# A change to a kernel

A Trainium2 kernel in raw Bass. Each change is traced through the code before it is run; then its result is given, and at the end why.

## The inputs

From the reference program:

~~~python
kernel_name = 'mk_recurrent_d1_jaxref_r8_341a5f'
_drawn_inputs = setup_inputs
def setup_inputs(seed: int=0):
    np.random.seed(seed)
    _w = jnp.asarray
    def _L0_attn_setup():
        import jax, jax.numpy as jnp
        import numpy as np
        import math
        B, S, DM = (1, 256, 512)
        H, HKV, HD = (32, 8, 128)
        EPS = 1e-06
        NEG_INF = -1e+30
        def _alibi_slopes(n_heads: int) -> np.ndarray:
            start = 2 ** (-2 ** (-(math.log2(n_heads) - 3)))
            return np.array([start * start ** i for i in range(n_heads)], dtype=np.float32)
        def _rmsnorm(t, w):
            tf = t.astype(jnp.float32)
            inv = jax.lax.rsqrt(jnp.mean(tf * tf, axis=-1, keepdims=True) + EPS)
            return (tf * inv * w).astype(t.dtype)
        key = jax.random.key(seed)
        ks = jax.random.split(key, 5)
        std = 0.02
        return {'x': jax.random.normal(ks[0], (B, S, DM), dtype=jnp.float32), 'Wq': jax.random.normal(ks[1], (H * HD, DM), dtype=jnp.float32) * std, 'Wk': jax.random.normal(ks[2], (HKV * HD, DM), dtype=jnp.float32) * std, 'Wv': jax.random.normal(ks[3], (HKV * HD, DM), dtype=jnp.float32) * std, 'Wo': jax.random.normal(ks[4], (H * HD, DM), dtype=jnp.float32).T * (std / math.sqrt(2 * 32)), 'q_norm_w': jnp.ones((HD,), dtype=jnp.float32), 'k_norm_w': jnp.ones((HD,), dtype=jnp.float32)}
    _L0_attn_in = _L0_attn_setup()
    def _L0_ffn_setup():
        import jax, jax.numpy as jnp
        import numpy as np
        B, S, H, I = (4, 256, 512, 1376)
        key = jax.random.key(seed)
        k0, k1, k2, k3 = jax.random.split(key, 4)
        scale = 0.02
        return {'x': jax.random.normal(k0, (B, S, H), dtype=jnp.float32), 'w_gate': jax.random.normal(k1, (I, H), dtype=jnp.float32) * scale, 'w_up': jax.random.normal(k2, (I, H), dtype=jnp.float32) * scale, 'w_down': jax.random.normal(k3, (H, I), dtype=jnp.float32) * scale}
    _L0_ffn_in = _L0_ffn_setup()
    _d = {'L0_attn_x': _L0_attn_in['x'], 'L0_attn_Wq': _L0_attn_in['Wq'], 'L0_attn_Wk': _L0_attn_in['Wk'], 'L0_attn_Wv': _L0_attn_in['Wv'], 'L0_attn_Wo': _L0_attn_in['Wo'], 'L0_attn_q_norm_w': _L0_attn_in['q_norm_w'], 'L0_attn_k_norm_w': _L0_attn_in['k_norm_w'], 'L0_ffn_w_gate': _L0_ffn_in['w_gate'], 'L0_ffn_w_up': _L0_ffn_in['w_up'], 'L0_ffn_w_down': _L0_ffn_in['w_down']}
    _x0 = _d['L0_attn_x']
    _d['L0_attn_x'] = jax.random.normal(jax.random.fold_in(jax.random.key(seed), 1), (2, 1024, 512), dtype=_x0.dtype)
    del _x0
    return _d
def setup_inputs(seed=0):
    import zlib
    import numpy as np
    out = dict(_drawn_inputs(seed))
    spreads = {'L0_attn_q_norm_w': (1.0, 0.6), 'L0_attn_k_norm_w': (1.0, 0.6)}
    factors = {'L0_attn_Wq': 8.0,
     'L0_attn_Wk': 8.0,
     'L0_attn_Wv': 8.0,
     'L0_attn_Wo': 8.0,
     'L0_ffn_w_gate': 8.0,
     'L0_ffn_w_up': 8.0,
     'L0_ffn_w_down': 8.0}
    for name, (base, spread) in spreads.items():
        noise = np.random.default_rng([zlib.crc32(name.encode()), seed]).standard_normal(out[name].shape)
        drawn = base * np.exp(spread * noise) if base else spread * noise
        out[name] = jnp.asarray(drawn.astype(out[name].dtype))
    for name, factor in factors.items():
        out[name] = (out[name] * factor).astype(out[name].dtype)
    return out
~~~

## The kernel

This version passes the check below. Parts that the changes do not touch are left out, as marked.

~~~python
from contextlib import ExitStack
import numpy as np
import concourse.bass as bass
from concourse import mybir
F32 = mybir.dt.float32
F32R = mybir.dt.float32r
I32 = mybir.dt.int32
ALU = mybir.AluOpType
ACT = mybir.ActivationFunctionType
AX = mybir.AxisListType
P = 128
B, S, D = 2, 1024, 512
TILES = S // P
DC = D // P
H, HKV = 32, 8
G = H // HKV
UNITS = HKV
INNER = 1376
# ... lines 19 to 25 stand in the diff
NW = D + KV
NGU = 2 * DC * P
NCH = NGU + D
NQK = (G + 1) * P
VBUFS = 4
GATES = 3
MASK = 2.0 ** 110
# ... lines 33 to 38 stand in the diff
TURNS = TILES * (TILES + 1) // 2
BEFORE = [TILES] + list(range(1, TILES))
RING_PER_STEP = 2
TURN_AT = [sum(BEFORE[1:i + 1]) - BEFORE[i] for i in range(TILES)] + [TURNS - TILES]
RBANKS = 3
RING = TURNS + RING_PER_STEP * TILES
RING_AT = [RING_PER_STEP - TILES]
# ... lines 46 to 53 left out
def ring_bank(r):
    return RING_BANK[r % RING]
# ... lines 56 to 61 left out
def build(nc, x, w_qkv, w_o, w_ffn, q_norm, k_norm, rel, slopes, inv_slopes, ident_in, out):
    ctx = ExitStack()
    with ctx:
        def sb(name, shape, dt=F32):
            return ctx.enter_context(nc.sbuf_tensor(name, shape, dt))
        def psum(name, shape):
            return ctx.enter_context(nc.psum_tensor(name, shape, F32))
        def sem(name):
            return ctx.enter_context(nc.semaphore(name))
        xT_hi, xT_lo = sb("xT_hi", [P, DC, S], F32R), sb("xT_lo", [P, DC, S], F32R)
        y = sb("y", [P, TILES, D])
        qkv_raw, o_raw = sb("qkv_raw", [P, DC, NW]), sb("o_raw", [P, G * D])
# ... lines 74 to 79 left out
        probs = [sb("probs0", [P, G, S - P]), sb("probs1", [P, G, S])]
# ... lines 81 to 85 left out
        v_nat = sb("v_nat", [P, VBUFS, P])
        rel_sb, ident = sb("rel_sb", [P, S]), sb("ident", [P, P])
        slope, inv_slope = sb("slope", [P, G]), sb("inv_slope", [P, G + 1])
        norm_w, wcol = sb("norm_w", [P, 2]), sb("wcol", [P, 1])
# ... lines 90 to 95 stand in the diff
        f_raw = [w_raw[:, k * NCH:(k + 1) * NCH] for k in range(2)]
        gu_hi, gu_lo = [[w[:, k * NGU:(k + 1) * NGU] for k in range(2)] for w in (kv_hi, kv_lo)]
        d_hi, d_lo = [[w[:, k, :] for k in range(2)] for w in (qT_hi, qT_lo)]
        probs0 = probs[0][:, :, :].rearrange("p g n -> p (g n)")
# ... lines 100 to 103 left out
        xn = probs[1][:, :, :].rearrange("p g n -> p (g n)").rearrange("p (t d) -> p t d", d=D)
        qkv_ps = psum("qkv_ps", [P, 2 * BANK])
        score_ps = psum("score_ps", [P, 2, BANK])
        ring_ps = psum("ring_ps", [P, RBANKS, BANK])
        out_ps = psum("out_ps", [P, BANK])
# ... lines 109 to 119 stand in the diff
        stats_done, mv_done = sem("stats_done"), sem("mv_done")
        xn_done, xT_turned, xT_high, xT_low = sem("xn_done"), sem("xT_turned"), sem("xT_high"), sem("xT_low")
        y_free, y_zero = sem("y_free"), sem("y_zero")
        w_high, w_split, o_high = sem("w_high"), sem("w_split"), sem("o_high")
        o_split = sem("o_split")
        projected, squared, summed, rq_done = sem("projected"), sem("squared"), sem("summed"), sem("rq_done")
        qk_done, v_staged, v_high, v_split = sem("qk_done"), sem("v_staged"), sem("v_high"), sem("v_split")
        scored, biased, exped = sem("scored"), sem("biased"), sem("exped")
        ring_full, ring_high, ring_lowd = sem("ring_full"), sem("ring_high"), sem("ring_lowd")
# ... lines 129 to 134 stand in the diff
        f_gu_done, f_silu_done, f_prod_done = sem("f_gu_done"), sem("f_silu_done"), sem("f_prod_done")
        f_high, f_low, f_down = sem("f_high"), sem("f_low"), sem("f_down")
        gate_done, gated, out_ready, stored = sem("gate_done"), sem("gated"), sem("out_ready"), sem("stored")
        wcol_done = sem("wcol_done")
        sp_passed = sem("sp_passed")
        block = ctx.enter_context(nc.Block())
        def units(b, body):
            for g in range(UNITS):
                body(b * UNITS + g, g == 0, g == UNITS - 1)
        def feed(body):
# ... lines 145 to 150 stand in the diff
        def _(sp):
            def alone(sem, value):
                sp.wait_ge(sem, value)
                sp.sem_inc(sp_passed, 1)
            def load_unit(g):
                sp.dma_start(qkv_raw[:, :, :].rearrange("p c n -> p (c n)"),
                             w_qkv[bass.ds(g, 1), :, :].rearrange("a p n -> p (a n)")).then_inc(qkv_in, 16)
            def load_o(g):
                sp.dma_start(o_raw[:, :], w_o[bass.ds(g, 1), :, :].rearrange("a p n -> p (a n)")).then_inc(o_in, 16)
            def load_inv(g):
                sp.dma_start(inv_slope[:, :], inv_slopes[bass.ds(g, 1), :, :].rearrange("a p n -> p (a n)")).then_inc(inv_in, 16)
            def load_slope(g):
                sp.dma_start(slope[:, :], slopes[bass.ds(g, 1), :, :].rearrange("a p n -> p (a n)")).then_inc(slope_in, 16)
# ... lines 164 to 176 stand in the diff
            sp.sem_inc(y_free, 1)
            for b in range(B):
                for g in range(UNITS - 1):
                    U = b * UNITS + g
                    alone(w_split, (U + 1) * DC)
# ... lines 182 to 226 left out
        def _(pe):
# ... lines 228 to 231 left out
            def project(U, i, acc, early):
                if not early:
                    pe.wait_ge(qk_done, tile(U, i) - 1)
                    pe.wait_ge(v_staged, tile(U, i) - 1)
                for c in range(DC):
                    if i == 0:
                        pe.wait_ge(w_split, U * DC + c + 1)
                    for xT, w in ((xT_hi, qkv_hi), (xT_hi, qkv_lo), (xT_lo, qkv_hi)):
                        a = xT[:, c, i * P:(i + 1) * P]
                        go, end = c == 0 and xT is xT_hi and w is qkv_hi, c == DC - 1 and xT is xT_lo
                        pe.matmul(acc[:, 0:BANK], a, w[:, c, 0:D], start=go, stop=end)
                        mm = pe.matmul(acc[:, BANK:BANK + KV], a, w[:, c, D:NW], start=go, stop=end)
                mm.then_inc(projected, 1)
            def turn_q(U, i, r, first, t):
                ring_free(U, r, first)
                pe.wait_ge(qk_done, t)
                for h in range(G):
                    tr = pe.transpose(ring_ps[:, ring_bank(r), h * P:(h + 1) * P], qk[i % 2][:, h * P:(h + 1) * P], ident[:, :])
                tr.then_inc(ring_full, 1)
            def turn_k(U, i, r, first):
                ring_free(U, r, first)
                pe.transpose(ring_ps[:, ring_bank(r), 0:P], qk[i % 2][:, G * P:NQK], ident[:, :]).then_inc(ring_full, 1)
            def scores(U, i, k, first):
                n = SCORE_AT[i] + k
                h, part = k // HEAD_CHUNKS[i], k % HEAD_CHUNKS[i]
                lo, hi = part * BANK, min((part + 1) * BANK, (i + 1) * P)
                if k == 0:
                    low = 1 if first and i == 0 else RING_AT[i] - 1
                    pe.wait_ge(ring_lowd, U * RING + low + 1)
# ... lines 261 to 267 stand in the diff
                r, p = RING_AT[i] + j, (i - 1) % TILES
                ring_free(U, r, first)
                for h in range(G):
                    if j == 0:
                        pe.wait_ge(divided, (U * TILES + i - 1) * G + h + 1)
                    tr = pe.transpose(ring_ps[:, ring_bank(r), h * P:(h + 1) * P],
                                      probs[p % 2][:, h, j * P:(j + 1) * P], ident[:, :])
                tr.then_inc(ring_full, 1)
            def weigh(U, i, j, turns, first):
# ... lines 277 to 282 left out
                for v, pt in ((v_hi, pT_hi), (v_hi, pT_lo), (v_lo, pT_hi)):
                    mm = pe.matmul(out_ps[:, :], v[:, j * P:(j + 1) * P], pt[:, slot, :],
# ... lines 285 to 287 left out
            def out_project(U, i, heads=range(G)):
                if heads[0] == 0:
                    pe.wait_ge(att_split, U * TILES + i - 1)
                for h in heads:
                    if i == 2 and h % 2 == 0:
                        pe.wait_ge(o_split, 2 * U + h // 2 + 1)
                    for a, w in ((attT_hi, o_hi), (attT_hi, o_lo), (attT_lo, o_hi)):
                        mm = pe.matmul(out_ps[:, :], a[:, h * P:(h + 1) * P], w[:, h * D:(h + 1) * D],
                                       start=(h == 0 and a is attT_hi and w is o_hi),
                                       stop=(h == G - 1 and a is attT_lo))
                if heads[-1] == G - 1:
                    mm.then_inc(out_proj, 1)
# ... lines 300 to 309 stand in the diff
                    return
                if first and i == 1:
                    pe.wait_ge(qk_done, tile(U, 2))
                    pe.wait_ge(v_staged, tile(U, 2))
                elif not (last and i >= TILES - 2):
# ... lines 315 to 324 left out
                for k in range(slots):
# ... lines 326 to 335 left out
                    if ahead and turns and k == turns + 1:
                        turn_q(U, (i + 1) % TILES, RING_AT[i] + BEFORE[i], first, tile(U, i + 1))
                        turn_k(U, (i + 1) % TILES, RING_AT[i] + BEFORE[i] + 1, first)
                    if 0 <= k - LAG < turns:
                        weigh(U, i, k - LAG, turns, first)
# ... lines 341 to 350 stand in the diff
                    n = b * CHUNKS + c
                    pe.wait_ge(f_gu_split, n + 1)
                    if c not in (0, 1):
                        pe.wait_ge(f_prod_done, n - 1)
                    for part, acc in ((0, gate_ps[k]), (1, up_ps[k])):
                        for d in range(DC):
                            for w, xT in ((gu_hi, xT_hi), (gu_hi, xT_lo), (gu_lo, xT_hi)):
                                at = (part * DC + d) * P
                                mm = pe.matmul(acc, w[k][:, at:at + P], xT[:, d, half * BANK:(half + 1) * BANK],
                                               start=(d == 0 and w is gu_hi and xT is xT_hi),
                                               stop=(d == DC - 1 and w is gu_lo))
                    mm.then_inc(f_gu_done, 1)
                def down(c, k):
# ... lines 364 to 370 left out
                    for t in range(HT):
                        for a, w in ((pT_hi, d_hi), (pT_hi, d_lo), (pT_lo, d_hi)):
                            mm = pe.matmul(down_ps[t], a[:, k, t * P:(t + 1) * P], w[k],
# ... lines 374 to 376 left out
                def chunk(c, k, half):
# ... lines 378 to 381 left out
                    if c == CHUNKS - 1:
                        if b + 1 < B:
                            pe.wait_ge(f_prod_done, (b + 1) * CHUNKS)
                            for t in range(HT):
                                turn_x(b + 1, t)
                        down(c, k)
                def unit(U, first, last):
# ... lines 389 to 398 stand in the diff
                    for i in range(TILES + 2 if last else TILES):
                        if i == TILES + 1:
                            gate_up(0, 0, 0)
                        step(U, i, first, last)
# ... lines 403 to 405 left out
        def _(act):
            def square(acc, t, first):
                act.wait_ge(projected, t)
                if not first:
                    act.wait_ge(summed, t - 1)
                act.activation(qk_sq, acc[:, 0:(G + 1) * P], ACT.Square).then_inc(squared, 1)
            def stage_v(acc, i, t, early):
                if not early:
                    act.wait_ge(v_split, t - VBUFS)
                act.activation(v_nat[:, i % VBUFS, :], acc[:, BANK + P:BANK + KV], ACT.Copy).then_inc(v_staged, 1)
            def high_q(U, i, r):
                act.wait_ge(ring_full, U * RING + r + 1)
                act.activation(qT_hi[:, i % 2, :], ring_ps[:, ring_bank(r), :],
                               ACT.Copy, scale=wcol[:, 0:1]).then_inc(ring_high, 1)
            def high_k(U, i, r):
                act.wait_ge(ring_full, U * RING + r + 1)
                act.activation(kT_hi[:, i * P:(i + 1) * P], ring_ps[:, ring_bank(r), 0:P], ACT.Copy).then_inc(ring_high, 1)
            def exp(U, i, h):
                act.wait_ge(biased, U * SCORES + SCORE_AT[i] + (h + 1) * HEAD_CHUNKS[i])
                row = probs[i % 2][:, h, 0:(i + 1) * P]
                act.activation(row, row, ACT.Exp, scale=-1.0, bias=low_min[:, i % 2, h, HEAD_CHUNKS[i] - 1:HEAD_CHUNKS[i]],
                               accum_out=row_sum[:, i % 2, h:h + 1]).then_inc(exped, 1)
            def high_probs(U, i, j, first):
# ... lines 429 to 432 left out
                act.activation(pT_hi[:, n % SLOTS, :], ring_ps[:, ring_bank(r), :], ACT.Copy).then_inc(ring_high, 1)
            def high_att(U, i):
                act.wait_ge(weighed, U * TURNS + (TURN_AT[i] if i <= TILES else TURNS))
                act.activation(attT_hi[:, :], out_ps[:, :], ACT.Copy).then_inc(att_high, 1)
            def high_o(U, part, used):
                if part == 0:
                    act.wait_ge(o_in, (U + 1) * 16)
                    if used:
                        act.wait_ge(out_proj, U * TILES)
# ... lines 442 to 457 stand in the diff
                    act.wait_ge(f_in[k], (b * (CHUNKS // 2) + c // 2 + 1) * 16)
                    if c == 0:
                        act.wait_ge(biased, (b + 1) * UNITS * SCORES)
                    elif c == 1:
                        act.wait_ge(weighed, (b + 1) * UNITS * TURNS)
                    else:
                        act.wait_ge(f_gu_done, n - 1)
                    act.activation(gu_hi[k], f_raw[k][:, 0:NGU], ACT.Copy).then_inc(f_gu_high, 1)
                def high_down(c, k):
                    n = b * CHUNKS + c
                    if c not in (0, 1):
                        act.wait_ge(f_down, (n - 1) * HT)
                    act.activation(d_hi[k], f_raw[k][:, NGU:NCH], ACT.Copy).then_inc(f_d_high, 1)
# ... lines 471 to 482 stand in the diff
                        stage_v(qkv_ps, 3, tile(U, 3), True)
                        return
# ... lines 485 to 494 left out
                    for k in range(slots + 1):
                        if k < turns:
                            high_probs(U, i, k, first)
                        if ahead and turns and k == turns + 1:
                            high_q(U, (i + 1) % TILES, RING_AT[i] + BEFORE[i])
                            high_k(U, (i + 1) % TILES, RING_AT[i] + BEFORE[i] + 1)
                        if 1 <= k <= chunks and k % HEAD_CHUNKS[i] == 0:
                            exp(U, i, k // HEAD_CHUNKS[i] - 1)
                        if k < 2 and i == 1 and not first:
# ... lines 504 to 510 stand in the diff
                            high_gate_up(0, 0)
                            high_down(0, 0)
                def unit(U, first, last):
# ... lines 514 to 523 stand in the diff
                        step(U, i, first, last)
                def chunk(c, k, half):
                    n = b * CHUNKS + c
# ... lines 527 to 529 left out
                    if c not in (0, 1):
                        act.wait_ge(f_down, (n - 1) * HT)
                    act.activation(pT_hi[:, k, :], f_prod[k], ACT.Copy).then_inc(f_high, 1)
# ... lines 533 to 539 left out
                    if c in (FC, CHUNKS - 1):
                        for t in range(HT):
                            m = (0 if c == FC else HT) + t
                            act.wait_ge(f_down, (b * CHUNKS + (m // HT + 1) * FC - 1) * HT + t + 1)
                            if m >= GATES:
                                act.wait_ge(gated, b * TILES + m - GATES + 1)
                            act.activation(f_gate[m % GATES], down_ps[t], ACT.Silu).then_inc(gate_done, 1)
# ... lines 547 to 549 left out
        def _(dve):
            def sum_squares(t, first):
                dve.wait_ge(squared, t)
                if not first:
# ... lines 554 to 559 stand in the diff
                dve.tensor_tensor(out=qk[i % 2].rearrange("p (g n) -> p g n", g=G + 1),
                                  in0=acc[:, 0:(G + 1) * P].rearrange("p (g n) -> p g n", g=G + 1),
                                  in1=rq[:, :].unsqueeze(2).to_broadcast([P, G + 1, P]), op=ALU.mult).then_inc(qk_done, 1)
            def low_q(U, i, r):
                dve.wait_ge(ring_high, U * RING + r + 1)
                dve.scalar_tensor_tensor(out=qT_lo[:, i % 2, :], in0=ring_ps[:, ring_bank(r), :],
                                         scalar=wcol[:, 0:1], in1=qT_hi[:, i % 2, :].bitcast(F32),
                                         op0=ALU.mult, op1=ALU.subtract).then_inc(ring_lowd, 1)
            def low_k(U, i, r):
# ... lines 569 to 575 stand in the diff
                if k == 0 and i == 0:
                    dve.wait_ge(slope_in, (U + 1) * 16)
                if part:
                    dve.wait_ge(biased, U * SCORES + n)
# ... lines 580 to 586 stand in the diff
                r, n = RING_AT[i] + j, TURN_AT[i] + j
                dve.wait_ge(ring_high, U * RING + r + 1)
                dve.tensor_tensor(out=pT_lo[:, n % SLOTS, :], in0=ring_ps[:, ring_bank(r), :],
                                  in1=pT_hi[:, n % SLOTS, :].bitcast(F32), op=ALU.subtract).then_inc(ring_lowd, 1)
            def divide(U, i):
                dve.wait_ge(exped, (U * TILES + i + 1) * G)
                dve.reciprocal(rec[:, :], row_sum[:, i % 2, :]).then_inc(rec_done, 1)
                dve.wait_ge(rec_done, U * TILES + i + 1)
                for h in range(G):
                    row = probs[i % 2][:, h, 0:(i + 1) * P]
                    dve.tensor_scalar(row, row, rec[:, h:h + 1], None, ALU.mult).then_inc(divided, 1)
# ... lines 598 to 601 left out
            def add_y(U, i, copy):
                p = (i - 2) % TILES
                dve.wait_ge(out_proj, U * TILES + i - 1)
                if copy:
# ... lines 606 to 625 stand in the diff
            dve.wait_ge(wcol_done, 1)
# ... lines 627 to 652 stand in the diff
                    if not (first and i < 2):
                        low_att(U, i)
                    if i <= TILES and not (first and i == 0):
                        divide(U - (i == 0), (i - 1) % TILES)
                    if not (last and i >= TILES - 2) and not (first and i == 1):
# ... lines 658 to 669 left out
                    for k in range(slots):
# ... lines 671 to 680 left out
                        if k == 2 and not (last and i >= TILES - 2):
                            scale_qk(qkv_ps, (i + 2) % TILES, tile(U, i + 2))
                        if ahead and turns and k == turns + 1:
                            low_q(U, (i + 1) % TILES, RING_AT[i] + BEFORE[i])
# ... lines 685 to 692 stand in the diff
                        sum_squares(tile(U, 1), False)
                        low_q(U, 0, 0)
                        low_k(U, 0, 1)
                    for i in range(TILES + 2 if last else TILES):
                        step(U, i, first, last)
                units(b, unit)
                def chunk(c, k, half):
# ... lines 700 to 703 left out
                    dve.tensor_tensor(out=f_prod[k], in0=up_ps[k], in1=f_silu[k], op=ALU.mult).then_inc(f_prod_done, 1)
                    dve.wait_ge(f_high, n + 1)
                    dve.tensor_tensor(out=pT_lo[:, k, :], in0=f_prod[k], in1=pT_hi[:, k, :].bitcast(F32),
# ... lines 707 to 714 stand in the diff
                    for m in {FC: (0, 1), FC + 1: (2, 3), CHUNKS - 1: range(HT, TILES)}.get(c, ()):
                        dve.wait_ge(gate_done, b * TILES + m + 1)
                        dve.tensor_tensor(out=y[:, m, :], in0=y[:, m, :], in1=f_gate[m % GATES], op=ALU.mult).then_inc(gated, 1)
                        if m % HT == 0:
                            dve.wait_ge(x_again_in, (b * HALVES + m // HT + 1) * 16)
                        dve.wait_ge(gated, b * TILES + m + 1)
                        dve.tensor_tensor(out=y[:, m, :], in0=y[:, m, :], in1=x_again[:, m % HT, :], op=ALU.add).then_inc(out_ready, 1)
                feed(chunk)
        @block.gpsimd
        def _(pool):
            def chained(ins, done, count):
                ins.then_inc(pool_chain, 1)
                pool.wait_ge(pool_chain, done + count)
            def rsqrt(src, at, mul, add, factor, out, out_done, done):
                xx, aa, yy, zz = rs_x[:, at], rs_a[:, at], rs_y[:, at], rs_z[:, at]
                chained(pool.tensor_scalar(xx, src, mul, add, ALU.mult, ALU.add), done, 1)
                chained(pool.tensor_scalar(yy.bitcast(I32), xx.bitcast(I32), -0.5, RSQRT_SEED, ALU.mult, ALU.add), done, 2)
                chained(pool.tensor_tensor(out=aa, in0=yy, in1=yy, op=ALU.mult), done, 3)
                chained(pool.tensor_tensor(out=aa, in0=aa, in1=xx, op=ALU.mult), done, 4)
                chained(pool.tensor_scalar(aa, aa, -RSQRT_C1, RSQRT_C0, ALU.mult, ALU.add), done, 5)
                chained(pool.tensor_tensor(out=yy, in0=aa, in1=yy, op=ALU.mult), done, 6)
                chained(pool.tensor_tensor(out=aa, in0=yy, in1=yy, op=ALU.mult), done, 7)
                if factor is not None:
                    pool.tensor_tensor(out=zz, in0=yy, in1=factor, op=ALU.mult).then_inc(pool_side, 1)
                chained(pool.tensor_tensor(out=aa, in0=aa, in1=xx, op=ALU.mult), done, 8)
                chained(pool.tensor_scalar(xx, aa, 0.375, -1.25, ALU.mult, ALU.add), done, 9)
                chained(pool.tensor_tensor(out=aa, in0=aa, in1=xx, op=ALU.mult), done, 10)
                chained(pool.tensor_scalar(aa, aa, 1.0, 1.875, ALU.mult, ALU.add), done, 11)
                if factor is not None:
                    pool.wait_ge(pool_side, out_done)
                    pool.tensor_tensor(out=out, in0=aa, in1=zz, op=ALU.mult).then_inc(rq_done, 1)
                else:
                    pool.tensor_tensor(out=out, in0=aa, in1=yy, op=ALU.mult).then_inc(x_rs_done, 1)
            def split(hi, lo, src, high, high_count, done):
                pool.tensor_copy(hi, src).then_inc(high, 1)
                pool.wait_ge(high, high_count)
                pool.tensor_tensor(out=lo, in0=src, in1=hi.bitcast(F32), op=ALU.subtract).then_inc(done, 1)
            def low_w(U, chunks=range(DC)):
                for c in chunks:
                    pool.wait_ge(w_high, U * DC + c + 1)
                    pool.tensor_tensor(out=qkv_lo[:, c, :], in0=qkv_raw[:, c, :], in1=qkv_hi[:, c, :].bitcast(F32),
                                       op=ALU.subtract).then_inc(w_split, 1)
            def low_o(U):
                for k, part in enumerate(o_parts):
# ... lines 759 to 772 stand in the diff
                    pool.tensor_tensor(out=gu_lo[k], in0=f_raw[k][:, 0:NGU], in1=gu_hi[k].bitcast(F32),
                                       op=ALU.subtract).then_inc(f_gu_split, 1)
                def low_down(c, k):
                    pool.wait_ge(f_d_high, b * CHUNKS + c + 1)
                    pool.tensor_tensor(out=d_lo[k], in0=f_raw[k][:, NGU:NCH], in1=d_hi[k].bitcast(F32),
                                       op=ALU.subtract).then_inc(f_d_split, 1)
                def norms(U, i):
                    t = tile(U, i)
# ... lines 781 to 788 stand in the diff
                    pool.wait_ge(v_staged, tile(U, i))
                    split(v_hi[:, i * P:(i + 1) * P], v_lo[:, i * P:(i + 1) * P], v_nat[:, i % VBUFS, :], v_high, tile(U, i), v_split)
                def step(U, i, first, last):
                    if i >= TILES:
# ... lines 793 to 799 stand in the diff
                    if i == TILES - 3 and U + 1 < B * UNITS:
                        low_w(U + 1)
# ... lines 802 to 810 stand in the diff
                    if c in (0, 1):
# ... lines 812 to 823 stand in the diff
def kernel(L0_attn_x, L0_attn_Wq, L0_attn_Wk, L0_attn_Wv, L0_attn_Wo, L0_attn_q_norm_w, L0_attn_k_norm_w,
           L0_ffn_w_gate, L0_ffn_w_up, L0_ffn_w_down):
# ... lines 826 to 862 left out
~~~

## The check

Each version is built for the chip and then run in the instruction-level simulator with its race detector on. The run must end, and the outputs must be finite and agree with the reference within bounds. A version can fail by a data race, a semaphore race, a deadlock, NaN or inf, wrong values, a read of memory that it has not written, or a refusal by the build. The simulator fills memory that was never written with NaN and refuses most reads of bytes that still belong to an earlier tile. The race detector takes semaphore waits and drains, with what follows from them, as order. Queue order serves between TensorE's matmuls and transposes, except in the row-tile case below; on another engine it does not order a compute instruction's write after an earlier compute instruction's read, whatever the distance. It also counts as data races, when nothing orders them, two engines on one PSUM bank and 32-partition quadrant, reads included; two matmuls from different row tiles of one tiling mode into one bank and quadrant; and two Pool instructions in which different Q7 cores both read or both write the same 16 partitions, the cores being counted from each operand's start partition. A wait on an engine's compute instruction covers its earlier compute instructions. Most reads of SBUF or PSUM bytes last written under another tensor's name are refused, padding included.

## Change 1, to the kernel above

~~~diff
--- before.py
+++ after.py
@@ -19,7 +19,8 @@
 FC = -(-INNER // P)
 HALVES = 2
 CHUNKS = HALVES * FC
-CHAINS = UNITS * TILES + HALVES
+EARLY = 4
+CHAINS = UNITS * TILES - EARLY + HALVES
 HT = TILES // HALVES
 BANK = 512
 KV = 2 * P
@@ -33,6 +34,8 @@
 LN_EPS, RMS_EPS = 1e-5, 1e-6
 RSQRT_SEED, RSQRT_C0, RSQRT_C1 = float(0x5F1FFFF9), 0.703952253 * 2.38924456, 0.703952253
 CHAIN = 11
+EARLY_CHAIN = 9
+FIRST_X = (0, 2, HT, TILES)
 HEAD_CHUNKS = [-(-(i + 1) * P // BANK) for i in range(TILES)]
 SCORE_AT = [G * sum(HEAD_CHUNKS[:i]) for i in range(TILES + 1)]
 SCORES = SCORE_AT[TILES]
@@ -90,6 +93,7 @@
         low_min = sb("low_min", [P, 2, G, 2])
         row_sum, rec = sb("row_sum", [P, 2, G]), sb("rec", [P, G])
         sq_sum, rq = sb("sq_sum", [P, G + 1]), sb("rq", [P, G + 1])
+        early_x, early_a, early_y = [sb(name, [P, G + 1]) for name in ("early_x", "early_a", "early_y")]
         rs_x, rs_a, rs_y, rs_z = [sb(name, [P, TILES + G + 1]) for name in ("rs_x", "rs_a", "rs_y", "rs_z")]
         stats, mv = sb("stats", [P, TILES, 6]), sb("mv", [P, TILES, 2])
         w_raw = qkv_raw[:, :, :].rearrange("p c n -> p (c n)")
@@ -109,11 +113,14 @@
         gate_ps = [score_ps[:, k, :] for k in range(2)]
         up_ps = [qkv_ps[:, k * BANK:(k + 1) * BANK] for k in range(2)]
         down_ps = [ring_ps[:, k, :] for k in range(RBANKS)] + [out_ps[:, :]]
+        first_xT_ps = down_ps + down_ps
         xT_ps = gate_ps + up_ps + down_ps
         first_ps = score_ps[:, :, :].rearrange("p a n -> p (a n)")
         assert HT == len(down_ps)
         ident_loaded, rel_in, w_in = sem("ident_loaded"), sem("rel_in"), sem("w_in")
         x_in = [sem("x_in0"), sem("x_in1")]
+        first_x_in = [sem("first_x_in0"), sem("first_x_in1"), sem("first_x_in2")]
+        first_w_in = [sem(f"first_w_in{c}") for c in range(DC)]
         x_again_in = sem("x_again_in")
         qkv_in, o_in, slope_in, inv_in = sem("qkv_in"), sem("o_in"), sem("slope_in"), sem("inv_in")
         f_in = [sem("f_in0"), sem("f_in1")]
@@ -129,6 +136,7 @@
         weighed, rec_done, divided = sem("weighed"), sem("rec_done"), sem("divided")
         att_high, att_split = sem("att_high"), sem("att_split")
         out_proj, y_added = sem("out_proj"), sem("y_added")
+        early_chain = sem("early_chain")
         pool_chain, pool_side, x_rs_done = sem("pool_chain"), sem("pool_side"), sem("x_rs_done")
         f_gu_high, f_d_high = sem("f_gu_high"), sem("f_d_high")
         f_gu_split, f_d_split = sem("f_gu_split"), sem("f_d_split")
@@ -145,6 +153,14 @@
             for c in range(CHUNKS):
                 body(c, c % 2, c // FC)
         o_parts = [slice(k * 2 * D, (k + 1) * 2 * D) for k in range(2)]
+        def xT_bank(row, t):
+            return (xT_ps if row else first_xT_ps)[t]
+        def score_of(n, width, first):
+            if first and n < G:
+                return out_ps[:, 0:width] if n % 2 == 0 else ring_ps[:, ring_bank(1), 0:width]
+            return score_ps[:, n % 2, 0:width]
+        def early(t):
+            return (t - 1) % (UNITS * TILES) < EARLY
         def tile(U, i):
             return U * TILES + i + 1
         @block.sync
@@ -164,13 +180,21 @@
             def load_x(to, row, half, sem):
                 sp.dma_start(to, x[bass.ds(row, 1), half * BANK:(half + 1) * BANK, :].rearrange("a (t p) d -> p (a t) d", p=P)
                              ).then_inc(sem, 16)
-            load_x(xn[:, 0:HT, :], 0, 0, x_in[0])
-            sp.dma_start(ident[:, :], ident_in).then_inc(ident_loaded, 16)
+            def load_first_x(part):
+                lo, hi = FIRST_X[part:part + 2]
+                sp.dma_start(xn[:, lo:hi, :], x[0:1, lo * P:hi * P, :].rearrange("a (t p) d -> p (a t) d", p=P)
+                             ).then_inc(first_x_in[part], 16)
+            load_first_x(0)
+            for c in range(DC):
+                sp.dma_start(qkv_raw[:, c, :], w_qkv[0:1, :, c * NW:(c + 1) * NW].rearrange("a p n -> p (a n)")
+                             ).then_inc(first_w_in[c], 16)
+                if c == 0:
+                    sp.dma_start(ident[:, :], ident_in).then_inc(ident_loaded, 16)
+            load_first_x(1)
             sp.dma_start(norm_w[:, 0:1], q_norm).then_inc(w_in, 16)
             sp.dma_start(norm_w[:, 1:2], k_norm).then_inc(w_in, 16)
-            load_x(xn[:, HT:TILES, :], 0, 1, x_in[1])
-            load_unit(0)
             load_inv(0)
+            load_first_x(2)
             sp.dma_start(rel_sb[:, :], rel).then_inc(rel_in, 16)
             load_slope(0)
             load_o(0)
@@ -261,7 +285,7 @@
                 if not (first and n < 2):
                     pe.wait_ge(biased, U * SCORES + n - 1)
                 for q, kt in ((qT_hi, kT_hi), (qT_hi, kT_lo), (qT_lo, kT_hi)):
-                    mm = pe.matmul(score_ps[:, n % 2, 0:hi - lo], q[:, i % 2, h * P:(h + 1) * P], kt[:, lo:hi],
+                    mm = pe.matmul(score_of(n, hi - lo, first), q[:, i % 2, h * P:(h + 1) * P], kt[:, lo:hi],
                                    start=(q is qT_hi and kt is kT_hi), stop=(q is qT_lo))
                 mm.then_inc(scored, 1)
             def turn_probs(U, i, j, first):
@@ -300,10 +324,10 @@
             def step(U, i, first, last):
                 ahead = not (last and i >= TILES - 1)
                 if first and i == 0:
+                    pe.wait_ge(v_staged, tile(U, 0))
+                    project(U, 2, first_ps, True)
                     for k in range(G):
                         scores(U, 0, k, True)
-                    pe.wait_ge(biased, U * SCORES + G)
-                    project(U, 2, first_ps, True)
                     turn_q(U, 1, RING_AT[0] + BEFORE[0], True, tile(U, 1))
                     turn_k(U, 1, RING_AT[0] + BEFORE[0] + 1, True)
                     project(U, 3, qkv_ps, True)
@@ -341,10 +365,12 @@
             pe.wait_ge(ident_loaded, 16)
             def turn_x(row, t):
                 pe.wait_ge(xn_done, row * TILES + t + 1)
+                if row == 0 and t >= HT:
+                    pe.wait_ge(xT_low, t - HT + 1)
                 for c in range(DC):
-                    tr = pe.transpose(xT_ps[t][:, c * P:(c + 1) * P], xn[:, t, c * P:(c + 1) * P], ident[:, :])
+                    tr = pe.transpose(xT_bank(row, t)[:, c * P:(c + 1) * P], xn[:, t, c * P:(c + 1) * P], ident[:, :])
                 tr.then_inc(xT_turned, 1)
-            for t in range(HT):
+            for t in range(FIRST_X[1]):
                 turn_x(0, t)
             for b in range(B):
                 def gate_up(c, k, half):
@@ -389,10 +415,17 @@
                     if first:
                         pe.wait_ge(xT_low, b * TILES + 2)
                         project(U, 0, first_ps, True)
-                        for i in range(HT, TILES):
-                            turn_x(b, i)
-                        pe.wait_ge(xT_low, b * TILES + HT)
+                        if b == 0:
+                            for i in range(FIRST_X[1], HT):
+                                turn_x(b, i)
+                        else:
+                            for i in range(HT, TILES):
+                                turn_x(b, i)
+                            pe.wait_ge(xT_low, b * TILES + HT)
                         project(U, 1, qkv_ps, True)
+                        if b == 0:
+                            for i in range(HT, TILES):
+                                turn_x(b, i)
                         pe.wait_ge(xT_low, b * TILES + TILES)
                         turn_q(U, 0, 0, True, tile(U, 0))
                         turn_k(U, 0, 1, True)
@@ -442,16 +475,16 @@
                 act.activation(o_hi[:, o_parts[part]], o_raw[:, o_parts[part]], ACT.Copy).then_inc(o_high, 1)
             def high_w(U, c):
                 act.activation(qkv_hi[:, c, :], qkv_raw[:, c, :], ACT.Copy).then_inc(w_high, 1)
-            act.wait_ge(qkv_in, 16)
-            for c in range(DC):
-                high_w(0, c)
-            act.wait_ge(wcol_done, 1)
             def high_x(row, t):
                 act.wait_ge(xT_turned, row * TILES + t + 1)
                 act.activation(xT_hi[:, :, t * P:(t + 1) * P],
-                               xT_ps[t].rearrange("p (c n) -> p c n", c=DC), ACT.Copy).then_inc(xT_high, 1)
-            for t in range(HT):
-                high_x(0, t)
+                               xT_bank(row, t).rearrange("p (c n) -> p c n", c=DC), ACT.Copy).then_inc(xT_high, 1)
+            for c in range(DC):
+                act.wait_ge(first_w_in[c], 16)
+                high_w(0, c)
+                if 1 <= c <= FIRST_X[1]:
+                    high_x(0, c - 1)
+            act.wait_ge(wcol_done, 1)
             for b in range(B):
                 def high_gate_up(c, k):
                     n = b * CHUNKS + c
@@ -471,12 +504,12 @@
                 def step(U, i, first, last):
                     ahead = not (last and i >= TILES - 1)
                     if first and i == 0:
+                        square(first_ps, tile(U, 2), False)
+                        stage_v(first_ps, 2, tile(U, 2), True)
+                        high_q(U, 1, RING_AT[0] + BEFORE[0])
+                        high_k(U, 1, RING_AT[0] + BEFORE[0] + 1)
                         for h in range(G):
                             exp(U, 0, h)
-                        high_q(U, 1, RING_AT[0] + BEFORE[0])
-                        high_k(U, 1, RING_AT[0] + BEFORE[0] + 1)
-                        square(first_ps, tile(U, 2), False)
-                        stage_v(first_ps, 2, tile(U, 2), True)
                         high_o(U, 0, False)
                         high_o(U, 1, False)
                         square(qkv_ps, tile(U, 3), False)
@@ -504,7 +537,7 @@
                             high_o(U, k, True)
                         if i == TILES - 3 and k < DC and U + 1 < B * UNITS:
                             if k == 0:
-                                act.wait_ge(qkv_in, (U + 2) * 16)
+                                act.wait_ge(qkv_in, (U + 1) * 16)
                                 act.wait_ge(projected, tile(U, TILES - 1))
                             high_w(U + 1, k)
                         if i == TILES and k == LAG + 1:
@@ -514,10 +547,13 @@
                     if first:
                         square(first_ps, tile(U, 0), True)
                         stage_v(first_ps, 0, tile(U, 0), True)
-                        for t in range(HT, TILES):
+                        for t in range(HT, TILES) if b else range(FIRST_X[1], HT):
                             high_x(b, t)
                         square(qkv_ps, tile(U, 1), False)
                         stage_v(qkv_ps, 1, tile(U, 1), True)
+                        if b == 0:
+                            for t in range(HT, TILES):
+                                high_x(b, t)
                         high_q(U, 0, 0)
                         high_k(U, 0, 1)
                     for i in range(TILES + 2 if last else TILES):
@@ -554,6 +590,29 @@
                     dve.wait_ge(rq_done, t - 1)
                 dve.tensor_reduce(sq_sum[:, :], qk_sq.rearrange("p (g n) -> p g n", g=G + 1),
                                   AX.X, ALU.add).then_inc(summed, 1)
+                if early(t):
+                    dve.wait_ge(summed, t)
+                    b, nth = divmod(t - 1, UNITS * TILES)
+                    if nth == 0:
+                        dve.wait_ge(inv_in, (b * UNITS + 1) * 16)
+                    early_rsqrt(sq_sum[:, :], slice(0, G + 1), 1.0 / P, RMS_EPS, 1 + b * EARLY + nth)
+                    dve.scalar_tensor_tensor(out=rq[:, :], in0=early_y[:, :], scalar=0.375, in1=inv_slope[:, :],
+                                             op0=ALU.mult, op1=ALU.mult).then_inc(rq_done, 1)
+            def early_rsqrt(src, at, mul, add, nth):
+                xx, aa, yy = early_x[:, at], early_a[:, at], early_y[:, at]
+                done = nth * EARLY_CHAIN
+                def chained(ins, count):
+                    ins.then_inc(early_chain, 1)
+                    dve.wait_ge(early_chain, done + count)
+                chained(dve.tensor_scalar(xx, src, mul, add, ALU.mult, ALU.add), 1)
+                chained(dve.tensor_scalar(yy.bitcast(I32), xx.bitcast(I32), -0.5, RSQRT_SEED, ALU.mult, ALU.add), 2)
+                chained(dve.tensor_tensor(out=aa, in0=yy, in1=yy, op=ALU.mult), 3)
+                chained(dve.scalar_tensor_tensor(out=aa, in0=aa, scalar=-RSQRT_C1, in1=xx, op0=ALU.mult, op1=ALU.mult), 4)
+                chained(dve.scalar_tensor_tensor(out=yy, in0=aa, scalar=RSQRT_C0, in1=yy, op0=ALU.add, op1=ALU.mult), 5)
+                chained(dve.tensor_tensor(out=aa, in0=yy, in1=yy, op=ALU.mult), 6)
+                chained(dve.tensor_tensor(out=aa, in0=aa, in1=xx, op=ALU.mult), 7)
+                chained(dve.scalar_tensor_tensor(out=aa, in0=aa, scalar=-1.25 / 0.375, in1=aa, op0=ALU.add, op1=ALU.mult), 8)
+                chained(dve.scalar_tensor_tensor(out=yy, in0=aa, scalar=1.875 / 0.375, in1=yy, op0=ALU.add, op1=ALU.mult), 9)
             def scale_qk(acc, i, t):
                 dve.wait_ge(rq_done, t)
                 dve.wait_ge(v_staged, t)
@@ -569,7 +628,7 @@
                 dve.wait_ge(ring_high, U * RING + r + 1)
                 dve.tensor_tensor(out=kT_lo[:, i * P:(i + 1) * P], in0=ring_ps[:, ring_bank(r), 0:P],
                                   in1=kT_hi[:, i * P:(i + 1) * P].bitcast(F32), op=ALU.subtract).then_inc(ring_lowd, 1)
-            def bias(U, i, k):
+            def bias(U, i, k, first=False):
                 n = SCORE_AT[i] + k
                 h, part = k // HEAD_CHUNKS[i], k % HEAD_CHUNKS[i]
                 lo, hi = part * BANK, min((part + 1) * BANK, (i + 1) * P)
@@ -580,7 +639,7 @@
                 dve.wait_ge(scored, U * SCORES + n + 1)
                 at = S - (i + 1) * P + lo
                 dve.tensor_tensor_reduce(
-                    out=probs[i % 2][:, h, lo:hi], in0=score_ps[:, n % 2, 0:hi - lo], in1=rel_sb[:, at:at + hi - lo],
+                    out=probs[i % 2][:, h, lo:hi], in0=score_of(n, hi - lo, first), in1=rel_sb[:, at:at + hi - lo],
                     scale=slope[:, h:h + 1], scalar=low_min[:, i % 2, h, 0:1] if part else 3.0e38,
                     op0=ALU.add, op1=ALU.min, accum_out=low_min[:, i % 2, h, part:part + 1]).then_inc(biased, 1)
             def low_probs(U, i, j):
@@ -606,20 +665,29 @@
                     dve.tensor_copy(y[:, p, :], out_ps[:, :]).then_inc(y_added, 1)
                 else:
                     dve.tensor_tensor(out=y[:, p, :], in0=out_ps[:, :], in1=y[:, p, :], op=ALU.add).then_inc(y_added, 1)
+            def tile_stats(row, lo, hi):
+                for t in range(lo, hi):
+                    dve.bn_stats(stats[:, t, :], xn[:, t, :]).then_inc(stats_done, 1)
+                dve.wait_ge(stats_done, row * TILES + hi)
+                for t in range(lo, hi):
+                    dve.bn_aggr(mv[:, t, :], stats[:, t, :]).then_inc(mv_done, 1)
             def row_stats(row):
                 for half in range(HALVES):
-                    dve.wait_ge(x_in[half], (row + 1) * 16)
-                    for t in range(half * HT, (half + 1) * HT):
-                        dve.bn_stats(stats[:, t, :], xn[:, t, :]).then_inc(stats_done, 1)
-                    dve.wait_ge(stats_done, row * TILES + (half + 1) * HT)
-                    for t in range(half * HT, (half + 1) * HT):
-                        dve.bn_aggr(mv[:, t, :], stats[:, t, :]).then_inc(mv_done, 1)
-            def normalise_x(row, half):
-                dve.wait_ge(x_rs_done, row * HALVES + half + 1)
-                for t in range(half * HT, (half + 1) * HT):
+                    dve.wait_ge(x_in[half], row * 16)
+                    tile_stats(row, half * HT, (half + 1) * HT)
+            def normalise_x(row, lo, hi):
+                for t in range(lo, hi):
                     dve.tensor_scalar(xn[:, t, :], xn[:, t, :], mv[:, t, 0:1], rs_y[:, t:t + 1],
                                       ALU.subtract, ALU.mult).then_inc(xn_done, 1)
-            row_stats(0)
+            dve.wait_ge(first_x_in[0], 16)
+            tile_stats(0, 0, FIRST_X[1])
+            dve.wait_ge(mv_done, FIRST_X[1])
+            early_rsqrt(mv[:, 0:FIRST_X[1], 1], slice(0, FIRST_X[1]), 1.0, LN_EPS, 0)
+            dve.tensor_scalar(rs_y[:, 0:FIRST_X[1]], early_y[:, 0:FIRST_X[1]], 0.375, None, ALU.mult).then_inc(x_rs_done, 1)
+            dve.wait_ge(x_rs_done, 1)
+            normalise_x(0, 0, FIRST_X[1])
+            dve.wait_ge(first_x_in[1], 16)
+            tile_stats(0, FIRST_X[1], FIRST_X[2])
             dve.wait_ge(w_in, 32)
             dve.scalar_tensor_tensor(out=wcol[:, :], in0=norm_w[:, 0:1], scalar=float(P) ** -0.5, in1=norm_w[:, 1:2],
                                      op0=ALU.mult, op1=ALU.mult).then_inc(wcol_done, 1)
@@ -627,26 +695,30 @@
             def low_x(row, t):
                 dve.wait_ge(xT_high, row * TILES + t + 1)
                 dve.tensor_tensor(out=xT_lo[:, :, t * P:(t + 1) * P],
-                                  in0=xT_ps[t].rearrange("p (c n) -> p c n", c=DC),
+                                  in0=xT_bank(row, t).rearrange("p (c n) -> p c n", c=DC),
                                   in1=xT_hi[:, :, t * P:(t + 1) * P].bitcast(F32), op=ALU.subtract).then_inc(xT_low, 1)
-            normalise_x(0, 0)
             for c in range(DC // 2):
                 dve.wait_ge(w_high, c + 1)
                 dve.tensor_tensor(out=qkv_lo[:, c, :], in0=qkv_raw[:, c, :], in1=qkv_hi[:, c, :].bitcast(F32),
                                   op=ALU.subtract).then_inc(w_split, 1)
-            for t in range(HT):
+                low_x(0, c)
+            dve.wait_ge(x_rs_done, 2)
+            normalise_x(0, FIRST_X[1], FIRST_X[2])
+            dve.wait_ge(first_x_in[2], 16)
+            tile_stats(0, FIRST_X[2], FIRST_X[3])
+            for t in range(FIRST_X[1], HT):
                 low_x(0, t)
             dve.wait_ge(rel_in, 16)
             for b in range(B):
                 def step(U, i, first, last):
                     ahead = not (last and i >= TILES - 1)
                     if first and i == 0:
+                        scale_qk(qkv_ps, 1, tile(U, 1))
                         for k in range(G):
-                            bias(U, 0, k)
-                        scale_qk(qkv_ps, 1, tile(U, 1))
+                            bias(U, 0, k, True)
+                        sum_squares(tile(U, 2), False)
                         low_q(U, 1, RING_AT[0] + BEFORE[0])
                         low_k(U, 1, RING_AT[0] + BEFORE[0] + 1)
-                        sum_squares(tile(U, 2), False)
                         scale_qk(first_ps, 0, tile(U, 2))
                         sum_squares(tile(U, 3), False)
                         return
@@ -685,8 +757,12 @@
                             low_k(U, (i + 1) % TILES, RING_AT[i] + BEFORE[i] + 1)
                 def unit(U, first, last):
                     if first:
-                        normalise_x(b, 1)
-                        sum_squares(tile(U, 0), True)
+                        if b == 0:
+                            sum_squares(tile(U, 0), True)
+                            dve.wait_ge(x_rs_done, 3)
+                            normalise_x(b, HT, TILES)
+                        else:
+                            sum_squares(tile(U, 0), True)
                         for t in range(HT, TILES):
                             low_x(b, t)
                         scale_qk(first_ps, 0, tile(U, 0))
@@ -707,8 +783,10 @@
                                       op=ALU.subtract).then_inc(f_low, 1)
                     if c == FC + 2 and b + 1 < B:
                         row_stats(b + 1)
-                    if c == CHUNKS - 2 and b + 1 < B:
-                        normalise_x(b + 1, 0)
+                    if c in (CHUNKS - 4, CHUNKS - 2) and b + 1 < B:
+                        half = (c - CHUNKS + 4) // 2
+                        dve.wait_ge(x_rs_done, 1 + HALVES + half + 1)
+                        normalise_x(b + 1, half * HT, (half + 1) * HT)
                     if c == CHUNKS - 1 and b + 1 < B:
                         for t in range(HT):
                             low_x(b + 1, t)
@@ -759,14 +837,15 @@
                     pool.wait_ge(o_high, 2 * U + k + 1)
                     pool.tensor_tensor(out=o_lo[:, part], in0=o_raw[:, part], in1=o_hi[:, part].bitcast(F32),
                                        op=ALU.subtract).then_inc(o_split, 1)
-            def x_norms(row, half):
-                at = slice(half * HT, (half + 1) * HT)
+            def x_norms(row, half, first=0):
+                at = slice(half * HT + first, (half + 1) * HT)
                 pool.wait_ge(mv_done, row * TILES + (half + 1) * HT)
-                rsqrt(mv[:, at, 1], at, 1.0, LN_EPS, None, rs_y[:, at], row * HALVES + half + 1, (row * CHAINS + half) * CHAIN)
-            for half in range(HALVES):
-                x_norms(0, half)
+                rsqrt(mv[:, at, 1], at, 1.0, LN_EPS, None, rs_y[:, at], None, (row * CHAINS + half) * CHAIN)
+            pool.wait_ge(x_rs_done, 1)
+            x_norms(0, 0, FIRST_X[1])
             pool.wait_ge(w_split, DC // 2)
             low_w(0, range(DC // 2, DC))
+            x_norms(0, 1)
             for b in range(B):
                 def low_gate_up(c, k):
                     pool.wait_ge(f_gu_high, b * CHUNKS + c + 1)
@@ -781,8 +860,9 @@
                     if i % TILES == 0:
                         pool.wait_ge(inv_in, (U + 1 + i // TILES) * 16)
                     pool.wait_ge(summed, t)
-                    rsqrt(sq_sum[:, :], slice(TILES, TILES + G + 1), 1.0 / P, RMS_EPS, inv_slope[:, :], rq[:, :], t,
-                          ((b + 1) * HALVES + t - 1) * CHAIN)
+                    count = t - (b + 1) * EARLY
+                    rsqrt(sq_sum[:, :], slice(TILES, TILES + G + 1), 1.0 / P, RMS_EPS, inv_slope[:, :], rq[:, :], count,
+                          ((b + 1) * HALVES + count - 1) * CHAIN)
                 def split_v(U, i, first):
                     if i == 0 and not first:
                         pool.wait_ge(weighed, U * TURNS)
@@ -793,7 +873,7 @@
                         low_gate_up(i - TILES, i - TILES)
                     if i == TILES:
                         low_down(0, 0)
-                    if not (last and i >= TILES - 2):
+                    if not (last and i >= TILES - 2) and not early(tile(U, i + 2)):
                         norms(U, i + 2)
                     if i == 1:
                         low_o(U)
@@ -802,9 +882,6 @@
                     if i < TILES:
                         split_v(U, i, first)
                 def unit(U, first, last):
-                    if first:
-                        norms(U, 0)
-                        norms(U, 1)
                     for i in range(TILES + 2 if last else TILES):
                         step(U, i, first, last)
                 def chunk(c, k, half):
@@ -812,12 +889,10 @@
                         return
                     low_down(c - 1, 1 - k)
                     low_gate_up(c, k)
-                    if c == CHUNKS - 2 and b + 1 < B:
-                        x_norms(b + 1, 0)
+                    if c in (CHUNKS - 6, CHUNKS - 4) and b + 1 < B:
+                        x_norms(b + 1, (c - CHUNKS + 6) // 2)
                     if c == CHUNKS - 1:
                         low_down(c, k)
-                        if b + 1 < B:
-                            x_norms(b + 1, 1)
                 units(b, unit)
                 feed(chunk)
 _INS = ["x", "w_qkv", "w_o", "w_ffn", "q_norm", "k_norm", "rel", "slopes", "inv_slopes", "ident"]
~~~

### Trace

1. The diff, hunk by hunk.
 - Constants: `EARLY = 4`, `CHAINS` = 64-4+2 = 62, `EARLY_CHAIN = 9`, `FIRST_X = (0,2,4,8)`.
 - New SBUF `early_x/a/y` [P,5]; new sems `first_x_in`, `first_w_in`, `early_chain`.
 - `first_xT_ps = down_ps + down_ps`, `xT_bank`, `score_of` (out_ps and `ring_bank(1)`).
 - SP: first x in three parts, first weights in DC parts.
 - PE: scores through `score_of`; step 0 reordered; `turn_x` gains a row-0 wait; unit start split on b.
 - ACT: first `high_w`/`high_x` interleaved; `qkv_in` wait lowered; step 0 and unit start reordered.
 - DVE: an rsqrt chain of its own for early tiles; stats and normalisation split; both halves of row 1 normalised at chunks CHUNKS-4 and CHUNKS-2; unit no longer normalises for b=1.
 - Pool: counts, early norms dropped, `x_norms(1, ·)` at CHUNKS-6 and CHUNKS-4.

2. Do the load counts match? Unit 0 no longer increments `qkv_in`, so the load of unit U+1 is increment U+1, and the wait is `(U + 1) * 16`. `x_in[half]` first fires for row 1, and `row_stats(1)` waits for 16. Parts of x and w each have their own semaphore. They match.

3. Do the Pool chain counts match? `x_norms(0,0,2)` takes 0..11, `x_norms(0,1)` 11..22. The first norm is t=5: count=1, done=(2+0)*11=22. Tiles 5..64 make 60 chains, ending at 62*11=682. Row 1: (62+0)*11=682, then 693, ending at 704. Tile 69: count=61, done=(4+60)*11=704. `pool_side` counts only norms, and `out_done`=count. They agree.

4. DVE chain counts: nth=0 for the two x tiles, then 1..4 for b=0 and 5..8 for b=1, each times 9. Nine chained instructions per call; consistent.

5. Can `rq_done` or `x_rs_done` be met by the wrong engine? Pool's increment 5 follows `summed` 5, and `sum_squares(5)` first waits `rq_done` 4. For t=65, DVE has already waited `rq_done` 64 in `scale_qk`. `x_rs_done`: DVE makes 1, Pool waits for 1 and then makes 2 and 3; row 1 makes 4 and 5, and DVE waits 1+2+half+1 = 4 and 5. Ordered.

6. Does DVE overwrite rq while the preceding `scale_qk` reads it? Queue order alone would not do. `dve.wait_ge(summed, t)` waits on a reduce that follows `scale_qk(t-1)`, and such a wait covers earlier DVE work. The same wait frees `early_x` and `early_y`. Pool's t=5 read of `inv_slope` has no `inv_in` wait of its own; `summed` 5 follows DVE's `inv_in` wait.

7. Does the start deadlock? DVE normalises tiles 0 and 1, and PE turns them. ACT does `high_w` 0, 1, `high_x` 0, `high_w` 2, `high_x` 1, `high_w` 3. DVE alternates `w_split` and `low_x` 0, 1. Pool waits `mv_done` 4, set earlier in DVE order, and then does `low_w` 2, 3. `project(0,0)` runs, then turns 2 and 3, then `project(0,1)`, then turns 4..7 after `x_rs_done` 3. Each producer comes earlier on its queue. Tiles 4..7 of row 0 reuse the banks of 0..3, closed by `pe.wait_ge(xT_low, t - HT + 1)`.

8. Does `score_of` reach a busy bank? n=0 and 2 use out_ps; for b=0 its last reader is `low_x` of tile 7, covered by `xT_low` 8. n=1 and 3 use the bank of r=1, whose readers end at `ring_lowd` 2, waited at k=0. n=2 and 3 wait `biased` 1 and 2. The next turns are r=2 and r=3. `RING_BANK` and `ring_free` are left out, so whether those banks differ from `ring_bank(1)` cannot be shown.

9. `first_ps` and `qkv_ps` in step 0: `project(U,2,first_ps)` follows `turn_q(U,0)`, which waits `qk_done` 1, plus `v_staged` 1. `project(U,3,qkv_ps)` follows `turn_q` on `qk_done` 2, whose `scale_qk` waited `v_staged` 2. Closed.

10. What went with the removed `normalise_x(b, 1)` at b=1? Row 1 uses `xT_ps`, whose entries 4..7 are `down_ps[0..3]`, i.e. three ring banks and out_ps. These banks hold the last down projection. ACT reads them at c = CHUNKS-1 = 21: `act.activation(f_gate[m % GATES], down_ps[t], ACT.Silu)`, m=4..7.
 Before: DVE waited `gate_done` 5..8 in chunk 21, and only then, in unit 8, normalised tiles 4..7. PE's `pe.wait_ge(xn_done, row * TILES + t + 1)`, values 13..16, therefore followed all four Silu reads.
 After: `xn_done` 13..16 come at c = CHUNKS-2 = 20, before the last down projection ends.

11. Does another PE wait cover those reads? In unit 8, PE runs `pe.wait_ge(xT_low, b * TILES + 2)` (10), `project(8, 0, first_ps, True)`, and then `turn_x(1, 4..7)`.
 - `xT_low` 10 is DVE's `low_x(1,1)`. In chunk 21 that loop stands before `for m in {...}` with its `gate_done` waits, so it does not follow them.
 - `project` with early=True skips `qk_done` and `v_staged`; its `w_split` values 33..36 come from `low_w(8)` in unit 7.
 - The new wait `if row == 0 and t >= HT` excludes row 1.
 - `xT_low` 12 is waited only after the turns.
 - PE's queue places the turns after `down(21)`, but says nothing about ACT's reads.
 Nothing covers them.

12. How wide is the gap? Silu m=7 waits `gated` 8-3 = 5, hence DVE's multiply of m=4, while PE needs no such value before writing out_ps for t=7. PE write and ACT read share all four quadrants of one bank. The Trainium skill's PSUM page says such an overlap is not arbitrated and raises an error, and the values in the bank could be replaced as well. The order is missing on every schedule, whatever the timing.

13. Remaining places: `xn` for row 1 is normalised in place after its own `mv_done` and `x_rs_done`; the new operands are SBUF for Pool, and DVE reads at most one PSUM tensor in `bias`. These add no fault.

14. Weighing: counts and the start hold; step 8 leaves one unseen detail. Step 11 is an unordered PE write against ACT reads of down_ps at the hand-over from batch 0's FFN to batch 1, with no hidden line between. The forecast is a data race there, reported ahead of any comparison of values.

Verdict before the run: it fails with a data race (chance of passing: 6 in 100).

### Result

The version failed with a data race.

~~~text
PsumBankConflict: PSUM bank conflict (core 0): PE WRITE(ring_ps) and the earlier Activation READ(ring_ps) both use PSUM bank 4, partitions 0-31, and nothing orders them: the earlier instruction is Activation instruction #1021 and engine PE is only synchronized with Activation instructions through #1018.
Prior Instruction I-19947 : ACT Activation wait:S[gated]>=2 out=[dt.float32@probs0_set+2560:[[3584, 128], [1, 512]]] in=[dt.float32@ring_ps_set:[[1536, 128], [1, 512]], 0, 1, 0] func=ActivationFunctionType.Silu  update:S[gate_done]++1
Current Instruction I-9041 :  PE Matmult wait:S[xn_done]>=13 out=[dt.float32@ring_ps_set:[[1536, 128], [1, 128]]] in=[dt.float32@ident_set:[[128, 128], [1, 128]], dt.float32@probs1_set+2048:[[4096, 128], [1, 128]]] start_tensor_calc=True stop_tensor_calc=True is_transpose=True tile_size=(128, 128) tile_position=(0, 0) 
~~~

## Trying a fix

Steps 10 and 11 found it: PE's `xn_done` 13 is row 1, tile 4; ACT's `gated` 2 is the Silu of m=4, both on `down_ps[0]`. A repair needs `gate_done` 5 to 8 before these turns; waiting in `turn_x` keeps the early normalisation.

~~~diff
--- before.py
+++ after.py
@@ -368,4 +368,6 @@
                 if row == 0 and t >= HT:
                     pe.wait_ge(xT_low, t - HT + 1)
+                if row > 0 and t >= HT:
+                    pe.wait_ge(gate_done, (row - 1) * TILES + t + 1)
                 for c in range(DC):
                     tr = pe.transpose(xT_bank(row, t)[:, c * P:(c + 1) * P], xn[:, t, c * P:(c + 1) * P], ident[:, :])
~~~

For row 1, tiles 4 to 7 wait for `gate_done` 5 to 8, the Silu of the same bank. No cycle is visible: these reads need `f_down` and `gated` only, and `down(21)` and the turns of tiles 0 to 3 stand earlier on PE. The increments stay in ACT order. The remaining risk is a hidden fault at step 0, where `ring_free` and `RING_BANK` are left out; the printed waits there look sufficient. Chance of passing: 87 in 100.

The patched version passed the check.

The run confirms that the `gate_done` waits close the reported pair and that no other fault is found; the patched version was not run on a chip. The patch cures the fault. Row 1's last four turns wait for the Silus, while the early normalisation stays. The try's remark that no cycle is visible also rests on left-out lines: ACT's lines 533 to 539 stand on its queue before the Silus, so the reads need more than `f_down` and `gated`, and parts of PE's `down` and `chunk` are not printed. The passing run shows that no deadlock arises. The forecast's remark on step 0 partly rests on left-out `ring_free` and `RING_BANK`. No other printed place needs mending.

## Why change 1 failed

The deciding rule, that two engines on one PSUM bank and quadrant need an order, comes from the message and from the Trainium skill's PSUM page. That page reports an error and bad data on trn2 when such accesses overlap. Before the change, the place of `normalise_x(b, 1)` behind DVE's `gate_done` waits supplied the order. PE could also overwrite the bank before the Silu reads it. Whether the accesses overlap in time on a chip was not tested.

The trace in hindsight. The forecast was right, by the real cause. Steps 10 and 11 decided it: the lost `gate_done` order, and `xT_low` 10 not supplying it.

Step 14 is false in "with no hidden line between": ACT's lines 533 to 539, just before the Silus, are left out. Step 11's "Nothing covers them" rests on them, since row 1's `high_x` calls for tiles 0 and 1 would order the Silus if they stood after them. The message settles this: PE is synchronized only through #1018, short of #1021.

Step 8 also left a doubt on `RING_BANK` and `ring_free`; the patched version keeps that code and passes, which settles it for the checker only. The trace named no second fault.

To carry over. When a normalisation or other producer is moved earlier across a phase boundary, list the waits its engine had passed at the old place, and check whether a consumer that writes a reused buffer or PSUM bank relied on them to follow another engine's last accesses.
